# A change to a kernel

A Trainium2 kernel in Tile for eight cores. Each change is traced through the code before it is run; then its result is given, and at the end why.

## The inputs

From the reference program:

~~~python
kernel_name = 'mk_seq_preln_d1_jaxref_r8_8495e8'
~~~

The reference program's inputs, by name, type and shape, before any split over the cores:

~~~text
L0_attn_x: bfloat16 [4, 1024, 256]
L0_attn_z: bfloat16 [4, 256, 256]
L0_attn_W_bc: bfloat16 [128, 256]
L0_attn_W_dt: bfloat16 [256, 64]
L0_attn_b_dt: bfloat16 [256]
L0_attn_A_log: bfloat16 [256, 32]
L0_attn_D_param: bfloat16 [256]
L0_ffn_conv_w: bfloat16 [256, 2]
L0_ffn_Wq: bfloat16 [256, 128]
L0_ffn_Wk: bfloat16 [256, 128]
L0_ffn_Wv: bfloat16 [256, 256]
L0_ffn_Wg: bfloat16 [256, 256]
L0_ffn_router_w: bfloat16 [16, 16, 2]
L0_ffn_Wout: bfloat16 [256, 256]
~~~

## The kernel

This version passes the check below. Lines that stand in the diff are not repeated here, as marked.

~~~python
import math
from contextlib import ExitStack
import concourse.bass as bass
from concourse import mybir
F32 = mybir.dt.float32
BF = mybir.dt.bfloat16
HF = mybir.dt.float16
OP = mybir.AluOpType
ACT = mybir.ActivationFunctionType
AX = mybir.AxisListType
ENG = mybir.EngineType
GROUPS = [list(range(8))]
EPS = 1e-5
NG = 32
ZP = 128
def input_shard_spec():
    return {
        "L0_attn_x": (("core_a", "core_b"), None, None),
        "L0_attn_W_dt": ("hbm", None),
        "L0_attn_b_dt": ("hbm",),
        "L0_attn_A_log": ("hbm", None),
        "L0_attn_D_param": ("hbm",),
    }
def kernel(tc, ins, outs):
    nc = tc.nc
    V, S, G, T = nc.vector, nc.scalar, nc.gpsimd, nc.tensor
    out = outs[0]
    x = ins["L0_attn_x"]
    with ExitStack() as st:
        P = st.enter_context(tc.tile_pool(name="cst", bufs=1))
        PS = st.enter_context(tc.tile_pool(name="ps", bufs=1, space=bass.MemoryType.PSUM))
        early = st.enter_context(ExitStack())
        F = early.enter_context(tc.tile_pool(name="front", bufs=1))
        L = early.enter_context(tc.tile_pool(name="loop", bufs=3))
# ... lines 35 to 60 stand in the diff
        wdt = F.tile([128, 64], BF, name="wdt")
        alog = F.tile([32, 128], BF, name="alog")
        bdr = F.tile([128, 2, 128], BF, name="bdr")
        nc.sync.dma_start(out=wbc[:], in_=ins["L0_attn_W_bc"][:, :])
        nc.scalar.dma_start(out=wdt[:], in_=ins["L0_attn_W_dt"][:, :])
        for j in range(4):
            (nc.sync if j % 2 == 0 else nc.scalar).dma_start(
                out=xb[:, 2 * j : 2 * j + 2], in_=xr[:, 2 * j : 2 * j + 2]
            )
        nc.scalar.dma_start(
            out=bdr[:, 0], in_=ins["L0_attn_b_dt"][:].unsqueeze(0).broadcast_to([128, 128])
        )
        nc.sync.dma_start(
            out=alog[:], in_=ins["L0_attn_A_log"][:, :].flatten().rearrange("(g p) -> g p", p=128)
        )
# ... lines 76 to 85 stand in the diff
        G.memset(zer[:], 0.0)
        for t in (idb, idf):
            G.memset(t[:], 0.0)
            G.affine_select(
                out=t[:], in_=t[:], compare_op=OP.not_equal, fill=1.0, base=0,
# ... lines 91 to 96 stand in the diff
        G.memset(sel[:], 1.0)
        G.affine_select(
            out=sel[:], in_=sel[:], compare_op=OP.is_ge, fill=0.0, base=0,
            pattern=[[-32, 4]], channel_multiplier=1,
        )
        G.affine_select(
            out=sel[:], in_=sel[:], compare_op=OP.is_ge, fill=0.0, base=31,
            pattern=[[32, 4]], channel_multiplier=-1,
        )
        NW = 4
        ws_ = [F.tile([128, 1026], HF, name=f"w{i}") for i in range(NW)]
        for i in range(NW):
            G.memset(ws_[i][:, 0:1], 0.0)
        idr = F.tile([128, 32, 4, 32], HF, name="idr")
        def fill_idr(eng, i, n):
            o_ = idr[:, i : i + n].rearrange("p g d n -> p (g d) n")
            i_ = idh[:, 4 * i : 4 * i + 4 * n].unsqueeze(2).broadcast_to([128, 4 * n, 32])
            (eng.copy if eng is S else eng.tensor_copy)(out=o_, in_=i_)
        fill_idr(G, 0, 4)
        wsum = F.tile([128, 1], F32, name="wsum")
        V.tensor_reduce(out=wsum[:], in_=wbc[:], axis=AX.X, op=OP.add)
        V.tensor_scalar(out=wsum[:], in0=wsum[:], scalar1=1.0 / 256, scalar2=None, op0=OP.mult)
# ... lines 119 to 125 stand in the diff
        T.transpose(pw[0:64, 0:128], wdt[:], idb[:])
        wdtT = F.tile([64, 128], F32, name="wdtT")
        V.tensor_copy(out=wdtT[:], in_=pw[0:64, 0:128])
        for k in range(2):
            T.transpose(pc[:, 512 + 128 * k : 640 + 128 * k], wcf[:, 128 * k : 128 * k + 128], idf[:])
        for k in range(2):
            T.matmul(
                pc[:, 128 * k : 128 * k + 128], wcf[0:64, 128 * k : 128 * k + 128], wdtT[:],
                start=True, stop=True,
            )
        wall = F.tile([128, 2, 2, 192], HF, name="wall")
        ptv = pc[:, 512:768].rearrange("p (k n) -> p k n", k=2)[:, :, 64:128]
# ... lines 138 to 145 stand in the diff
                out=wrep[:, k],
                in_=wall[:, k // 2, k % 2, 128:192].rearrange("p (s n) -> p s n", s=2)
                .unsqueeze(2).broadcast_to([128, 2, 4, 32]),
            )
        pk = PS.tile([128, 2, 1024], BF, name="pk", tag="p0")
        xT = F.tile([128, 2, 1024], BF, name="xT")
        for c in range(8):
            for k in range(2):
                T.transpose(pk[:, k, 128 * c : 128 * c + 128], xb[:, c, 128 * k : 128 * k + 128], idb[:])
            if c % 2 == 1:
                S.copy(out=xT[:, :, 128 * (c - 1) : 128 * (c + 1)], in_=pk[:, :, 128 * (c - 1) : 128 * (c + 1)])
        T.transpose(pw[:, 1024:1056], alog[:], idb[0:32, 0:32])
# ... lines 158 to 174 stand in the diff
            n = 0
            for a in range(2):
                for k in range(2):
                    T.matmul(
                        o, xT[:, k, 128 * c : 128 * c + 128], wall[:, a, k], start=(n == 0), stop=(n == 3),
                        skip_group_check=True,
                    )
                    n += 1
        pB = pair(0, "pB")
        for r in range(2):
            for k in range(4):
                T.matmul(
                    pB[:, 512 * r : 512 * r + 512], wrep[:, k, 0].rearrange("p c n -> p (c n)"),
                    xT[:, k % 2, 512 * r : 512 * r + 512], start=(k == 0), stop=(k == 3),
                )
        def pdv(c, lo, hi):
            return pd[c // 4][:, (c // 2) % 2, 192 * (c % 2) + lo : 192 * (c % 2) + hi]
        zd = F.tile([128, 8, 128], F32, name="zd")
        d32 = F.tile([128, 8, 128], F32, name="d32")
        xcr = F.tile([128, 8, 128], F32, name="xcr")
        dth = F.tile([128, 8, 128], HF, name="dth")
        duh = F.tile([128, 8, 128], HF, name="duh")
        S.preload_act_table(ACT.Softplus)
        for h in range(2):
            for c in range(4 * h, 4 * h + 4):
                V.scalar_tensor_tensor(
                    out=zd[:, c], in0=pdv(c, 0, 128), scalar=rstd[:, c : c + 1], in1=bdr[:, 0],
                    op0=OP.mult, op1=OP.add,
# ... lines 203 to 210 stand in the diff
        bct = F.tile([128, 8, 64], F32, name="bct")
        tab = F.tile([128, 2, 1024], HF, name="tab")
        ptr_ = pair(1, "ptr", HF)
        dtT = F.tile([128, 1024], HF, name="dtT")
        duT = F.tile([128, 1024], HF, name="duT")
        for h in range(2):
            cs = slice(4 * h, 4 * h + 4)
            V.tensor_copy(out=dth[:, cs], in_=d32[:, cs])
            V.tensor_tensor(out=duh[:, cs], in0=d32[:, cs], in1=xcr[:, cs], op=OP.mult)
            for c in range(4 * h, 4 * h + 4):
                T.transpose(ptr_[:, 128 * c : 128 * c + 128], dth[:, c], idh[:])
            for c in range(4 * h, 4 * h + 4):
                T.transpose(ptr_[:, 1024 + 128 * c : 1152 + 128 * c], duh[:, c], idh[:])
            V.tensor_copy(out=dtT[:, 512 * h : 512 * h + 512], in_=ptr_[:, 512 * h : 512 * h + 512])
            V.tensor_copy(out=duT[:, 512 * h : 512 * h + 512], in_=ptr_[:, 1024 + 512 * h : 1536 + 512 * h])
        S.copy(out=tab[:, 0], in_=pB[:])
        for i in range(2):
            S.copy(
# ... lines 229 to 234 stand in the diff
            nc.sync.dma_start(
                out=dubs[g][:], in_=duT[4 * g : 4 * g + 4].unsqueeze(1).broadcast_to([4, 32, 1024])
            )
        npb = [0]
        def bcast(src, g, name):
            pb = pair((3, 2, 1)[npb[0] % 3], name)
            npb[0] += 1
            for r in range(2):
                T.matmul(
                    pb[:, 512 * r : 512 * r + 512], idr[:, g].rearrange("p d n -> p (d n)"),
                    src[:, 512 * r : 512 * r + 512], start=True, stop=True,
                )
            return pb
        def decay(g):
            pb = bcast(dtT, g, "pb")
            ats[g] = L.tile([128, 1024], HF, name="at")
            S.activation(ats[g][:], pb[:], ACT.Exp, scale=aneg[:, g : g + 1])
        def inject(g):
            G.tensor_tensor(out=ws_[g % NW][:, 1:1025], in0=tab[:, 0], in1=dubs[g][:], op=OP.mult)
        def scan(g):
            kt = L.tile([128, 1024], HF, name="kt")
            V.tensor_tensor_scan(
                out=kt[:], data0=ws_[g % NW][:, 0:1024], data1=ats[g][:], initial=0.0, op0=OP.add, op1=OP.mult
            )
            z = L.tile([128, 1024], HF, name="z")
            zs[g] = z
            zp = ZP if g < NG - 2 else 0
            V.tensor_tensor(out=z[:, zp:], in0=kt[:, zp:], in1=tab[:, 1, zp:], op=OP.mult)
            if zp:
                G.tensor_tensor(out=z[:, 0:zp], in0=kt[:, 0:zp], in1=tab[:, 1, 0:zp], op=OP.mult)
        load_du(1)
        load_du(2)
        fill_idr(G, 4, 4)
        decay(0)
        pdu = bcast(duT, 0, "pdu")
        V.tensor_tensor(out=ws_[0][:, 1:1025], in0=pdu[:], in1=tab[:, 0], op=OP.mult)
        pC = pair(0, "pC")
        for r in range(2):
            for k in range(4):
                T.matmul(
                    pC[:, 512 * r : 512 * r + 512], wrep[:, k, 1].rearrange("p c n -> p (c n)"),
                    xT[:, k % 2, 512 * r : 512 * r + 512], start=(k == 0), stop=(k == 3),
                )
        S.copy(out=tab[:, 1], in_=pC[:])
        inject(1)
        decay(1)
        yp = pair(0, "yp")
        for r in range(2):
            T.matmul(
                yp[:, 512 * r : 512 * r + 512], zer[:, 0:128], zer[:], start=True, stop=False, skip_group_check=True
# ... lines 285 to 318 stand in the diff
            if g + 2 < NG:
                decay(g + 2)
                inject(g + 2)
            scan(g)
            own(g)
            for c in range(8):
                ol = slice(128 * c + 4 * g, 128 * c + 4 * g + 4)
                T.matmul(
                    yp[:, ol], zs[g][:, 128 * c : 128 * c + 128], sel[:], start=False, stop=False,
                    skip_group_check=True,
                )
# ... lines 330 to 351 stand in the diff
            )
# ... lines 353 to 597 stand in the diff
~~~

## The check

Each version is built for the chip and then run in the instruction-level simulator with its race detector on. The run must end, and the outputs must be finite and agree with the reference within bounds. A version can fail by a data race, a semaphore race, a deadlock, NaN or inf, wrong values, a read of memory that it has not written, or a refusal by the build. The simulator fills memory that was never written with NaN and refuses most reads of bytes that still belong to an earlier tile. Tile gives a tile its slot at its first write; tiles of one tag take their slots in the order in which the code first writes them, while other ready work may be reordered; a deadlock over slots is found when the kernel is built.

## Change 1, to the kernel above

~~~diff
--- before.py
+++ after.py
@@ -35,26 +35,38 @@
         st.enter_context(tc.manual_schedule(engines={ENG.PE, ENG.Activation, ENG.DVE, ENG.Pool, ENG.SP}))
         def pair(i, name, dt=F32):
             return PS.tile([128, 1024 if dt == F32 else 2048], dt, name=name, tag=f"p{i}")
-        def rsqrt(out_, var_, n, name):
-            v = P.tile([128, n], F32, name=f"v_{name}")
-            y = P.tile([128, n], F32, name=f"y_{name}")
-            a = P.tile([128, n], F32, name=f"a_{name}")
+        def rsqrt_steps(pool, out_, var_, n, name):
+            v = pool.tile([128, n], F32, name=f"v_{name}")
+            y = pool.tile([128, n], F32, name=f"y_{name}")
+            a = pool.tile([128, n], F32, name=f"a_{name}")
             i32 = mybir.dt.int32
             V.tensor_scalar(out=v[:], in0=var_, scalar1=EPS, scalar2=None, op0=OP.add)
+            yield
             V.tensor_scalar(
                 out=a[:].bitcast(i32), in0=v[:].bitcast(i32), scalar1=1, scalar2=None,
                 op0=OP.logical_shift_right,
             )
+            yield
             V.tensor_scalar(
                 out=y[:].bitcast(i32), in0=a[:].bitcast(i32), scalar1=-1, scalar2=0x5F3759DF,
                 op0=OP.mult, op1=OP.add,
             )
+            yield
             for it in range(2):
                 V.tensor_tensor(out=a[:], in0=y[:], in1=y[:], op=OP.mult)
+                yield
                 V.scalar_tensor_tensor(out=a[:], in0=a[:], scalar=-0.5, in1=v[:], op0=OP.mult, op1=OP.mult)
+                yield
                 V.scalar_tensor_tensor(
                     out=out_ if it == 1 else y[:], in0=a[:], scalar=1.5, in1=y[:], op0=OP.add, op1=OP.mult
                 )
+                yield
+        def rsqrt(*args):
+            for _ in rsqrt_steps(*args):
+                pass
+        yrecv = P.tile([128, 8, 128], F32, name="yrecv")
+        PIECES = ((0, 2), (2, 3), (3, 4))
+        evs = [P.tile([128, 8, 256 * (b - a)], BF, name=f"ev{a}") for a, b in PIECES]
         xb = P.tile([128, 8, 256], BF, name="xb")
         xr = x[0].rearrange("(c p) d -> p c d", p=128)
         wbc = F.tile([128, 256], BF, name="wbc")
@@ -76,10 +88,6 @@
         nc.sync.dma_start(
             out=bdr[:, 1], in_=ins["L0_attn_D_param"][:].unsqueeze(0).broadcast_to([128, 128])
         )
-        def kload(name, key, n):
-            t = P.tile([128, 2, n], BF, name=name)
-            nc.sync.dma_start(out=t[:], in_=ins[key][:, :].rearrange("(k p) n -> p k n", p=128))
-            return t
         idb = F.tile([128, 128], BF, name="idb")
         idf = P.tile([128, 128], F32, name="idf")
         zer = F.tile([128, 512], HF, name="zer")
@@ -91,6 +99,9 @@
                 pattern=[[-1, 128]], channel_multiplier=1,
             )
         off = (V.partition_id() % 2) * 128
+        off_g = (G.partition_id() % 2) * 128
+        off_s = (S.partition_id() % 2) * 128
+        S.preload_act_table_set("natural_log_exp_and_others")
         idh = P.tile([128, 128], HF, name="idh")
         V.tensor_copy(out=idh[:], in_=idb[:])
         sel = P.tile([128, 4], HF, name="sel")
@@ -119,7 +130,7 @@
         wcf = F.tile([128, 256], F32, name="wcf")
         V.tensor_scalar(out=wcf[:], in0=wbc[:], scalar1=wsum[:], scalar2=None, op0=OP.subtract)
         warm = pair(3, "warm")
-        for i in range(10):
+        for i in range(5):
             T.matmul(warm[:, 0:512], zer[:, 0:128], zer[:], start=True, stop=True)
         pw = pair(1, "pw", BF)
         pc = pair(2, "pc")
@@ -138,8 +149,26 @@
         pcv = pc[:, 0:256].rearrange("p (k n) -> p k n", k=2)
         S.copy(out=wall[:, 0, :, 128:192], in_=ptv)
         S.copy(out=wall[:, 0, :, 0:128], in_=pcv)
+        st6 = F.tile([128, 8, 6], F32, name="st6")
+        mv = F.tile([128, 8, 2], F32, name="mv")
+        v8 = F.tile([128, 8], F32, name="v8")
+        lv = F.tile([128, 8], F32, name="lv")
+        rstd = P.tile([128, 8], F32, name="rstd")
+        r2 = F.tile([128, 8], F32, name="r2")
+        std = F.tile([128, 8], F32, name="std")
+        nmean = F.tile([128, 8], F32, name="nmean")
+        def stats(cs):
+            for c in cs:
+                V.bn_stats(out=st6[:, c], in_=xb[:, c])
+                if c:
+                    V.bn_aggr(out=mv[:, c - 1], in_=st6[:, c - 1])
+        stats((0, 1, 2, 3))
         V.tensor_tensor(out=wall[:, 1, :, 0:128], in0=pcv, in1=wall[:, 0, :, 0:128], op=OP.subtract)
         V.tensor_tensor(out=wall[:, 1, :, 128:192], in0=ptv, in1=wall[:, 0, :, 128:192], op=OP.subtract)
+        stats((4, 5, 6, 7))
+        V.bn_aggr(out=mv[:, 7], in_=st6[:, 7])
+        V.tensor_scalar(out=v8[:], in0=mv[:, :, 1], scalar1=EPS, scalar2=None, op0=OP.add)
+        V.tensor_scalar(out=nmean[:], in0=mv[:, :, 0], scalar1=-1.0, scalar2=None, op0=OP.mult)
         wrep = F.tile([128, 4, 2, 4, 32], HF, name="wrep")
         for k in range(4):
             G.tensor_copy(
@@ -158,17 +187,9 @@
         aneg = P.tile([128, 32], F32, name="aneg")
         S.activation(aneg[:], pw[:, 1024:1056], ACT.Exp)
         S.mul(out=aneg[:], in_=aneg[:], mul=-1.0)
-        st6 = F.tile([128, 8, 6], F32, name="st6")
-        mv = F.tile([128, 8, 2], F32, name="mv")
-        rstd = P.tile([128, 8], F32, name="rstd")
-        r2 = F.tile([128, 8], F32, name="r2")
-        nmean = F.tile([128, 8], F32, name="nmean")
-        for c in range(8):
-            V.bn_stats(out=st6[:, c], in_=xb[:, c])
-            V.bn_aggr(out=mv[:, c], in_=st6[:, c])
-        rsqrt(rstd[:], mv[:, :, 1], 8, "ln1")
-        V.tensor_tensor(out=r2[:], in0=rstd[:], in1=rstd[:], op=OP.mult)
-        V.tensor_scalar(out=nmean[:], in0=mv[:, :, 0], scalar1=-1.0, scalar2=None, op0=OP.mult)
+        S.activation(lv[:], v8[:], ACT.Ln)
+        S.activation(rstd[:], lv[:], ACT.Exp, scale=-0.5)
+        S.activation(r2[:], lv[:], ACT.Exp, scale=-1.0)
         pd = [PS.tile([128, 2, 512], F32, name=f"pd{i}", tag=f"p{2 + i}") for i in range(2)]
         for c in range(8):
             o = pd[c // 4][:, (c // 2) % 2, 192 * (c % 2) : 192 * (c % 2) + 192]
@@ -203,8 +224,8 @@
                 )
             S.activation(d32[:, 4 * h : 4 * h + 4], zd[:, 4 * h : 4 * h + 4], ACT.Softplus)
         for c in range(8):
-            V.tensor_scalar(
-                out=xcr[:, c], in0=xb[:, c, bass.ds(off, 128)], scalar1=nmean[:, c : c + 1],
+            G.tensor_scalar(
+                out=xcr[:, c], in0=xb[:, c, bass.ds(off_g, 128)], scalar1=nmean[:, c : c + 1],
                 scalar2=r2[:, c : c + 1], op0=OP.add, op1=OP.mult,
             )
         S.preload_act_table(ACT.Exp)
@@ -229,6 +250,9 @@
                 out=bct[:, 4 * i : 4 * i + 4].rearrange("p (b c) n -> p b c n", b=2),
                 in_=pd[i][:, :, 0:384].rearrange("p b (c n) -> p b c n", c=2)[:, :, :, 128:192],
             )
+        cc = st.enter_context(
+            tc.collective(replica_groups=GROUPS, shared_outs=[yrecv[:]] + [e[:] for e in evs], sems=4)
+        )
         dubs, ats, zs = {}, {}, {}
         def load_du(g):
             dubs[g] = L.tile([128, 1024], HF, name="dub", bufs=4)
@@ -285,34 +309,82 @@
             )
         xce = F.tile([128, 8, 128], F32, name="xce")
         due = F.tile([128, 8, 128], F32, name="due")
+        xst = F.tile([128, 8, 128], F32, name="xst")
         gbc = F.tile([128, 8, 32], F32, name="gbc")
         gt_ = F.tile([128, 8], F32, name="gt_")
         def own(step):
             if step == 0:
                 V.tensor_tensor(out=gbc[:], in0=bct[:, :, 0:32], in1=bct[:, :, 32:64], op=OP.mult)
                 V.tensor_reduce(out=gt_[:], in_=gbc[:], axis=AX.X, op=OP.add)
+                V.tensor_tensor(out=std[:], in0=v8[:], in1=rstd[:], op=OP.mult)
             elif 1 <= step < 5:
                 cs = slice(2 * step - 2, 2 * step)
                 G.tensor_tensor(out=due[:, cs], in0=d32[:, cs], in1=xcr[:, cs], op=OP.mult)
             elif 5 <= step < 9:
                 for c in (2 * step - 10, 2 * step - 9):
                     S.mul(out=due[:, c], in_=due[:, c], mul=gt_[:, c : c + 1])
-                    S.activation(
-                        xce[:, c], xb[:, c, bass.ds(off_s, 128)], ACT.Identity, bias=nmean[:, c : c + 1]
-                    )
+                    S.mul(out=xce[:, c], in_=xcr[:, c], mul=v8[:, c : c + 1])
             elif 9 <= step < 13:
                 cs = slice(2 * step - 18, 2 * step - 16)
                 G.tensor_tensor(
                     out=xce[:, cs], in0=xce[:, cs], in1=bdr[:, 1].unsqueeze(1).broadcast_to([128, 2, 128]),
                     op=OP.mult,
                 )
+                for c in (2 * step - 18, 2 * step - 17):
+                    S.mul(out=xst[:, c], in_=xb[:, c, bass.ds(off_s, 128)], mul=std[:, c : c + 1])
             elif 13 <= step < 21:
                 c = step - 13
                 sl = slice(128 * c, 128 * c + 128)
-                T.matmul(yp[:, sl], idf[:], due[:, c], start=False, stop=False, skip_group_check=True)
-                T.matmul(yp[:, sl], idf[:], xce[:, c], start=False, stop=False, skip_group_check=True)
-        off_s = (S.partition_id() % 2) * 128
-        wk = wv = None
+                for t in (due, xce, xst):
+                    T.matmul(yp[:, sl], idf[:], t[:, c], start=False, stop=False, skip_group_check=True)
+        wk = P.tile([128, 2, 128], BF, name="wk")
+        wv = P.tile([128, 2, 256], BF, name="wv")
+        wq = P.tile([128, 2, 128], BF, name="wq")
+        wg = P.tile([128, 2, 256], BF, name="wg")
+        wo = P.tile([128, 2, 256], BF, name="wo")
+        rw = P.tile([128, 256, 2], BF, name="rw")
+        cwb = P.tile([128, 2, 2], BF, name="cwb")
+        cwf = P.tile([128, 2, 2], F32, name="cwf")
+        wgp = P.tile([128, 2, 16, 16], BF, name="wgp")
+        wkr = P.tile([128, 4, 2, 128], HF, name="wkr")
+        wkl = P.tile([128, 4, 2, 128], HF, name="wkl")
+        rc = P.tile([128, 3, 64, 4], F32, name="rc")
+        rs = P.tile([128, 3, 64, 4], F32, name="rs")
+        xr_ = P.tile([128, 3, 32, 2, 4], F32, name="xr_")
+        mask = P.tile([128, 4, 4, 16], F32, name="mask")
+        def wload(t, key):
+            nc.sync.dma_start(out=t[:], in_=ins[key][:, :].rearrange("(k p) n -> p k n", p=128))
+        def load_ffn_a():
+            wload(wk, "L0_ffn_Wk")
+            wload(wv, "L0_ffn_Wv")
+            nc.sync.dma_start(
+                out=rw[:].rearrange("p d r -> p (d r)"),
+                in_=ins["L0_ffn_router_w"][:, :, :].flatten().unsqueeze(0).broadcast_to([128, 512]),
+            )
+            nc.sync.dma_start(out=cwb[:], in_=ins["L0_ffn_conv_w"][:, :].rearrange("(k p) r -> p k r", p=128))
+        def load_ffn_b():
+            wload(wq, "L0_ffn_Wq")
+            wload(wg, "L0_ffn_Wg")
+            wop = ins["L0_ffn_Wout"][:, :].rearrange("(h e) n -> e h n", e=16)
+            for k in range(2):
+                nc.sync.dma_start(out=wo[:, k], in_=wop[8 * k : 8 * k + 8])
+        def prep_steps():
+            S.copy(out=cwf[:], in_=cwb[:])
+            yield
+            S.copy(out=wkr[:, 0], in_=wk[:])
+            yield
+            for k in range(2):
+                S.copy(out=wgp[:, k], in_=wg[:, k].rearrange("p (h e) -> p e h", e=16))
+                yield
+            wk3 = wk[:].rearrange("p k (h i) -> p (k h) i", i=4)
+            for dl in range(3):
+                for i in range(4):
+                    ang = (dl + 1) / 10000.0 ** (i / 4.0)
+                    S.mul(out=rc[:, dl, :, i], in_=wk3[:, :, i], mul=math.cos(ang))
+                    yield
+                    S.mul(out=rs[:, dl, :, i], in_=wk3[:, :, i], mul=math.sin(ang))
+                    yield
+        prep = prep_steps()
         for g in range(NG):
             if g + 3 < NG:
                 load_du(g + 3)
@@ -330,22 +402,12 @@
             if 1 <= g and 8 + 4 * (g - 1) < 32:
                 fill_idr(S, 8 + 4 * (g - 1), 4)
             if g == 2:
-                wk = kload("wk", "L0_ffn_Wk", 128)
-                wv = kload("wv", "L0_ffn_Wv", 256)
-                rw = P.tile([128, 256, 2], BF, name="rw")
-                nc.sync.dma_start(
-                    out=rw[:].rearrange("p d r -> p (d r)"),
-                    in_=ins["L0_ffn_router_w"][:, :, :].flatten().unsqueeze(0).broadcast_to([128, 512]),
-                )
+                load_ffn_a()
             if g == 4:
-                wq = kload("wq", "L0_ffn_Wq", 128)
-                wg = kload("wg", "L0_ffn_Wg", 256)
-                wo = kload("wo", "L0_ffn_Wout", 256)
-                cw = P.tile([128, 256, 2], BF, name="cw")
-                nc.sync.dma_start(
-                    out=cw[:].rearrange("p d r -> p (d r)"),
-                    in_=ins["L0_ffn_conv_w"][:, :].flatten().unsqueeze(0).broadcast_to([128, 512]),
-                )
+                load_ffn_b()
+            if g >= 12:
+                for _ in range(2):
+                    next(prep, None)
         for r in range(2):
             T.matmul(
                 yp[:, 512 * r : 512 * r + 512], zer[:, 0:128], zer[:], start=False, stop=True, skip_group_check=True
@@ -353,245 +415,312 @@
         S.preload_act_table(ACT.Silu)
         ysend = P.tile([128, 8, 128], F32, name="ysend")
         for c in range(8):
-            V.scalar_tensor_tensor(
-                out=ysend[:, c], in0=yp[:, 128 * c : 128 * c + 128], scalar=rstd[:, c : c + 1],
-                in1=xb[:, c, bass.ds(off, 128)], op0=OP.mult, op1=OP.add,
-            )
+            o_, i_ = ysend[:, c], yp[:, 128 * c : 128 * c + 128]
+            if c % 2 == 0:
+                V.tensor_scalar(out=o_, in0=i_, scalar1=rstd[:, c : c + 1], scalar2=None, op0=OP.mult)
+            else:
+                S.mul(out=o_, in_=i_, mul=rstd[:, c : c + 1])
+        inc = cc.remote_dma_broadcast_einops(
+            yrecv[:], ysend[:], remote_sem=cc.sems[0], rearrange="R P S F -> S P R F"
+        )
+        cc.wait_inc(cc.sems[0], inc, acquire=[yrecv[:]])
+        x1 = yrecv[:].rearrange("p (l f) d -> p l (f d)", l=4)
         early.close()
         Q = st.enter_context(tc.tile_pool(name="tail", bufs=1, reuse_waits="tile"))
-        yrecv = Q.tile([128, 8, 128], F32, name="yrecv")
-        evs = [Q.tile([128, 8, 512], BF, name=f"ev{i}") for i in range(2)]
-        cc = st.enter_context(
-            tc.collective(replica_groups=GROUPS, shared_outs=[yrecv[:], evs[0][:], evs[1][:]], sems=3)
-        )
-        inc = cc.remote_dma_broadcast_einops(
-            yrecv[:], ysend[:], remote_sem=cc.sems[0], rearrange="R P S F -> S P R F"
-        )
-        cc.wait_inc(cc.sems[0], inc, acquire=[yrecv[:]])
-        x1 = yrecv[:].rearrange("p (l f) d -> p l (f d)", l=4)
-        rot = P.tile([128, 3, 2, 4], F32, name="rot")
+        BK = [pair(i, f"bk{i}") for i in range(4)]
+        def bank(i):
+            return BK[i // 2][:, 512 * (i % 2) : 512 * (i % 2) + 512]
+        for _ in range(34):
+            T.matmul(bank(4), idh[:], wkr[:, :, 0], start=True, stop=True)
+        for _ in prep:
+            pass
         for dl in range(3):
-            for i in range(4):
-                ang = (dl + 1) / 10000.0 ** (i / 4.0)
-                G.memset(rot[:, dl, 0, i : i + 1], math.cos(ang))
-                G.memset(rot[:, dl, 1, i : i + 1], math.sin(ang))
-        BK = [pair(i, f"bk{i}") for i in range(4)]
-        def bank(i, name):
-            return BK[i // 2][:, 512 * (i % 2) : 512 * (i % 2) + 512]
-        wkr = Q.tile([128, 4, 2, 128], HF, name="wkr")
-        wkl = Q.tile([128, 4, 2, 128], HF, name="wkl")
-        G.tensor_copy(out=wkr[:, 0], in_=wk[:])
-        for dl in range(3):
-            xc = Q.tile([128, 32, 2, 4], F32, name=f"xc{dl}", tag="xc")
-            xs_ = Q.tile([128, 32, 2, 4], F32, name=f"xs{dl}", tag="xs")
-            cb = rot[:, dl, 0].unsqueeze(1).broadcast_to([128, 64, 4])
-            sb = rot[:, dl, 1].unsqueeze(1).broadcast_to([128, 64, 4])
-            wk3 = wk[:].rearrange("p k (h i) -> p (k h) i", i=4)
-            G.tensor_tensor(out=xc[:].rearrange("p h r i -> p (h r) i"), in0=wk3, in1=cb, op=OP.mult)
-            G.tensor_tensor(out=xs_[:].rearrange("p h r i -> p (h r) i"), in0=wk3, in1=sb, op=OP.mult)
-            xr_ = Q.tile([128, 32, 2, 4], F32, name=f"xr{dl}", tag="xr")
-            G.tensor_tensor(out=xr_[:, :, 0], in0=xc[:, :, 0], in1=xs_[:, :, 1], op=OP.add)
-            G.tensor_tensor(out=xr_[:, :, 1], in0=xc[:, :, 1], in1=xs_[:, :, 0], op=OP.subtract)
-            xf = xr_[:].rearrange("p h r i -> p (h r i)")
+            c4 = rc[:, dl].rearrange("p (h r) i -> p h r i", r=2)
+            s4 = rs[:, dl].rearrange("p (h r) i -> p h r i", r=2)
+            G.tensor_tensor(out=xr_[:, dl, :, 0], in0=c4[:, :, 0], in1=s4[:, :, 1], op=OP.add)
+            G.tensor_tensor(out=xr_[:, dl, :, 1], in0=c4[:, :, 1], in1=s4[:, :, 0], op=OP.subtract)
+            xf = xr_[:, dl].rearrange("p h r i -> p (h r i)")
             hf = wkr[:, dl + 1].rearrange("p k n -> p (k n)")
-            G.tensor_copy(out=hf, in_=xf)
+            S.copy(out=hf, in_=xf)
             G.tensor_tensor(out=wkl[:, dl + 1].rearrange("p k n -> p (k n)"), in0=xf, in1=hf, op=OP.subtract)
+        G.memset(mask[:], 0.0)
+        for l in range(4):
+            G.memset(mask[:, l, 0 : l + 1], 1.0)
         rd = Q.tile([128, 256], F32, name="rd")
         V.tensor_tensor(out=rd[:], in0=rw[:, :, 0], in1=rw[:, :, 1], op=OP.subtract)
         wvr = Q.tile([128, 2, 256], F32, name="wvr")
         V.tensor_tensor(out=wvr[:], in0=wv[:], in1=rd[:].unsqueeze(1).broadcast_to([128, 2, 256]), op=OP.mult)
         wdf = Q.tile([128, 2, 16], F32, name="wdf")
+        wvm = Q.tile([128, 32], F32, name="wvm")
+        wv3 = wv[:].rearrange("p k (h e) -> p (k h) e", e=16)
+        V.tensor_reduce(out=wvm[:], in_=wv3, axis=AX.X, op=OP.add)
         V.tensor_reduce(
             out=wdf[:].rearrange("p k h -> p (k h)"),
             in_=wvr[:].rearrange("p k (h e) -> p (k h) e", e=16), axis=AX.X, op=OP.add,
         )
+        V.tensor_scalar(out=wvm[:], in0=wvm[:], scalar1=1.0 / 16, scalar2=None, op0=OP.mult)
         wd = Q.tile([128, 2, 16], HF, name="wd")
         V.tensor_copy(out=wd[:], in_=wdf[:])
-        wvm = Q.tile([128, 32], F32, name="wvm")
-        wv3 = wv[:].rearrange("p k (h e) -> p (k h) e", e=16)
-        V.tensor_reduce(out=wvm[:], in_=wv3, axis=AX.X, op=OP.add)
-        V.tensor_scalar(out=wvm[:], in0=wvm[:], scalar1=1.0 / 16, scalar2=None, op0=OP.mult)
-        wvc = Q.tile([128, 2, 256], HF, name="wvc")
-        V.tensor_tensor(
-            out=wvc[:].rearrange("p k (h e) -> p (k h) e", e=16), in0=wv3,
-            in1=wvm[:].unsqueeze(2).broadcast_to([128, 32, 16]), op=OP.subtract,
-        )
-        cw0 = Q.tile([128, 256], BF, name="cw0")
-        cw1 = Q.tile([128, 256], BF, name="cw1")
-        G.tensor_copy(out=cw0[:], in_=cw[:, :, 0])
-        G.tensor_copy(out=cw1[:], in_=cw[:, :, 1])
+        wvc = Q.tile([128, 2, 16, 16], HF, name="wvc")
+        for k in range(2):
+            V.tensor_tensor(
+                out=wvc[:, k].rearrange("p e h -> p h e"), in0=wv3[:, 16 * k : 16 * k + 16],
+                in1=wvm[:, 16 * k : 16 * k + 16].unsqueeze(2).broadcast_to([128, 16, 16]), op=OP.subtract,
+            )
         s26 = Q.tile([128, 4, 6], F32, name="s26")
         mv2 = Q.tile([128, 4, 2], F32, name="mv2")
         rs2 = Q.tile([128, 4], F32, name="rs2")
+        nb2 = Q.tile([128, 4], F32, name="nb2")
         for l in range(4):
             V.bn_stats(out=s26[:, l], in_=x1[:, l])
-            V.bn_aggr(out=mv2[:, l], in_=s26[:, l])
-        rsqrt(rs2[:], mv2[:, :, 1], 4, "ln2")
+            if l:
+                V.bn_aggr(out=mv2[:, l - 1], in_=s26[:, l - 1])
+        V.bn_aggr(out=mv2[:, 3], in_=s26[:, 3])
+        rsqrt(Q, rs2[:], mv2[:, :, 1], 4, "ln2")
+        V.scalar_tensor_tensor(
+            out=nb2[:], in0=mv2[:, :, 0], scalar=-1.0, in1=rs2[:], op0=OP.mult, op1=OP.mult
+        )
         xn = Q.tile([128, 4, 256], F32, name="xn")
         for l in range(4):
-            V.tensor_scalar(
-                out=xn[:, l], in0=x1[:, l], scalar1=mv2[:, l, 0:1], scalar2=rs2[:, l : l + 1],
-                op0=OP.subtract, op1=OP.mult,
-            )
-        m0 = Q.tile([128, 3, 256], F32, name="m0")
-        xc_ = Q.tile([128, 4, 256], F32, name="xcv")
-        V.tensor_tensor(out=xc_[:], in0=xn[:], in1=cw1[:].unsqueeze(1).broadcast_to([128, 4, 256]), op=OP.mult)
-        G.tensor_tensor(out=m0[:], in0=xn[:, 0:3], in1=cw0[:].unsqueeze(1).broadcast_to([128, 3, 256]), op=OP.mult)
-        V.tensor_tensor(out=xc_[:, 1:4], in0=xc_[:, 1:4], in1=m0[:], op=OP.add)
-        xs = Q.tile([128, 4, 256], F32, name="xsl")
-        S.activation(xs[:].rearrange("p l d -> p (l d)"), xc_[:].rearrange("p l d -> p (l d)"), ACT.Silu)
-        ptr = [bank(0, "ptr0"), bank(1, "ptr1")]
-        xsT = Q.tile([128, 2, 2, 4, 128], HF, name="xsT")
+            if l in (1, 3):
+                S.activation(
+                    xn[:, l], x1[:, l], ACT.Identity, bias=nb2[:, l : l + 1], scale=rs2[:, l : l + 1]
+                )
+            else:
+                V.tensor_scalar(
+                    out=xn[:, l], in0=x1[:, l], scalar1=mv2[:, l, 0:1], scalar2=rs2[:, l : l + 1],
+                    op0=OP.subtract, op1=OP.mult,
+                )
+        m0 = Q.tile([128, 2, 384], F32, name="m0")
+        xcv = Q.tile([128, 2, 384], F32, name="xcv")
+        xs = Q.tile([128, 2, 512], F32, name="xs")
+        xsT = Q.tile([128, 2, 2, 512], HF, name="xsT")
+        for l in range(4):
+            for k in range(2):
+                T.transpose(
+                    bank(k)[:, 128 * l : 128 * l + 128], xn[:, l, 128 * k : 128 * k + 128], idf[:]
+                )
         for k in range(2):
-            for l in range(4):
-                T.transpose(ptr[k][:, 128 * l : 128 * l + 128], xs[:, l, 128 * k : 128 * k + 128], idf[:])
-            S.copy(out=xsT[:, 0, k].rearrange("p l t -> p (l t)"), in_=ptr[k][:])
-            V.tensor_tensor(
-                out=xsT[:, 1, k].rearrange("p l t -> p (l t)"), in0=ptr[k][:],
-                in1=xsT[:, 0, k].rearrange("p l t -> p (l t)"), op=OP.subtract,
-            )
-        pq = bank(4, "pq")
-        pkk = [bank(5, "pk0f"), bank(6, "pk1f"), bank(7, "pk2f")]
-        pv = [bank(2, "pv0"), bank(3, "pv1")]
-        pg = [bank(1, "pg0"), bank(0, "pg1")]
+            S.mul(out=m0[:, k], in_=bank(k)[:, 0:384], mul=cwf[:, k, 0:1])
+            V.scalar_tensor_tensor(
+                out=xcv[:, k], in0=bank(k)[:, 128:512], scalar=cwf[:, k, 1:2], in1=m0[:, k],
+                op0=OP.mult, op1=OP.add,
+            )
+        for k in range(2):
+            S.activation(xs[:, k, 0:128], bank(k)[:, 0:128], ACT.Silu, scale=cwf[:, k, 1:2])
+            S.activation(xs[:, k, 128:512], xcv[:, k], ACT.Silu)
+            V.tensor_copy(out=xsT[:, 0, k], in_=xs[:, k])
+            V.tensor_tensor(out=xsT[:, 1, k], in0=xs[:, k], in1=xsT[:, 0, k], op=OP.subtract)
         def proj(o, l, *terms):
             n, last = 0, 2 * len(terms) - 1
             for a, w_ in terms:
                 for k in range(2):
-                    T.matmul(o, xsT[:, a, k, l], w_[:, k], start=(n == 0), stop=(n == last), skip_group_check=True)
+                    T.matmul(
+                        o, xsT[:, a, k, 128 * l : 128 * l + 128], w_(k), start=(n == 0), stop=(n == last),
+                        skip_group_check=True,
+                    )
                     n += 1
-        pdl = pkk[1][:, 384:448]
+        pdl = bank(3)[:, 0:64]
         for l in range(4):
-            proj(pdl[:, 16 * l : 16 * l + 16], l, (0, wd))
+            proj(pdl[:, 16 * l : 16 * l + 16], l, (0, lambda k: wd[:, k]))
         for l in range(4):
-            proj(pq[:, 128 * l : 128 * l + 128], l, (0, wq), (1, wq))
-        kslot = {0: pkk[0][:, 0:512], 1: pkk[1][:, 0:384], 2: pkk[2][:, 0:256], 3: pkk[2][:, 256:384]}
-        for m in range(4):
-            for dl in range(4 - m):
-                terms = [(0, wkr[:, dl]), (1, wkr[:, dl])]
+            proj(
+                bank(2)[:, 128 * l : 128 * l + 128], l, (0, lambda k: wq[:, k]), (1, lambda k: wq[:, k])
+            )
+        for l in range(2):
+            for m in range(l + 1):
+                dl = l - m
+                terms = [(0, lambda k: wkr[:, dl, k]), (1, lambda k: wkr[:, dl, k])]
                 if dl:
-                    terms.append((0, wkl[:, dl]))
-                proj(kslot[m][:, 128 * dl : 128 * dl + 128], m, *terms)
+                    terms.append((0, lambda k: wkl[:, dl, k]))
+                proj(bank(4 + l)[:, 128 * m : 128 * m + 128], m, *terms)
         for l in range(4):
-            proj(pv[l // 2][:, 256 * (l % 2) : 256 * (l % 2) + 256], l, (0, wvc))
-        for l in range(4):
-            proj(pg[l // 2][:, 256 * (l % 2) : 256 * (l % 2) + 256], l, (0, wg))
+            proj(
+                bank(l // 2)[:, 256 * (l % 2) : 256 * (l % 2) + 256], l,
+                (0, lambda k: wvc[:, k].rearrange("p e h -> p (e h)")),
+            )
+        for l in range(2, 4):
+            for m in range(l + 1):
+                dl = l - m
+                terms = [(0, lambda k: wkr[:, dl, k]), (1, lambda k: wkr[:, dl, k])]
+                if dl:
+                    terms.append((0, lambda k: wkl[:, dl, k]))
+                proj(bank(4 + l)[:, 128 * m : 128 * m + 128], m, *terms)
         q = Q.tile([128, 4, 128], F32, name="q")
-        S.activation(q[:].rearrange("p l d -> p (l d)"), pq[:], ACT.Silu)
         th = Q.tile([128, 64], F32, name="th")
+        vv = Q.tile([128, 4, 256], HF, name="vv")
+        sg = Q.tile([128, 4, 256], HF, name="sg")
         S.activation(th[:], pdl, ACT.Abs)
         S.activation(th[:], th[:], ACT.Tanh, scale=0.5)
-        vv = Q.tile([128, 4, 256], HF, name="vv")
+        S.activation(q[:].rearrange("p l d -> p (l d)"), bank(2), ACT.Silu)
         for i in range(2):
-            S.copy(out=vv[:, 2 * i : 2 * i + 2].rearrange("p l d -> p (l d)"), in_=pv[i][:])
-        sg = Q.tile([128, 4, 256], HF, name="sg")
-        for i in range(2):
-            S.activation(sg[:, 2 * i : 2 * i + 2].rearrange("p l d -> p (l d)"), pg[i][:], ACT.Silu)
+            S.copy(out=vv[:, 2 * i : 2 * i + 2].rearrange("p l d -> p (l d)"), in_=bank(i))
         rt = Q.tile([128, 4, 16], F32, name="rt")
+        eq = Q.tile([128, 4, 4, 16], F32, name="eq")
+        cnt = Q.tile([128, 4, 16], F32, name="cnt")
+        inv = Q.tile([128, 4, 16], F32, name="inv")
+        ws = Q.tile([128, 4, 16], F32, name="ws")
+        ew = Q.tile([128, 4, 4, 16], F32, name="ew")
         V.tensor_scalar(out=rt[:].rearrange("p l h -> p (l h)"), in0=pdl, scalar1=0.0, scalar2=None, op0=OP.is_ge)
-        eq = Q.tile([128, 10, 16], F32, name="eq")
-        base = {0: 0, 1: 4, 2: 7, 3: 9}
-        for m in range(4):
-            n = 4 - m
-            V.tensor_tensor(
-                out=eq[:, base[m] : base[m] + n], in0=rt[:, m:4],
-                in1=rt[:, m : m + 1].broadcast_to([128, n, 16]), op=OP.is_equal,
-            )
-        cnt = Q.tile([128, 4, 16], F32, name="cnt")
-        G.tensor_copy(out=cnt[:], in_=eq[:, 0:4])
-        G.tensor_tensor(out=cnt[:, 1:4], in0=cnt[:, 1:4], in1=eq[:, 4:7], op=OP.add)
-        G.tensor_tensor(out=cnt[:, 2:4], in0=cnt[:, 2:4], in1=eq[:, 7:9], op=OP.add)
-        G.tensor_tensor(out=cnt[:, 3:4], in0=cnt[:, 3:4], in1=eq[:, 9:10], op=OP.add)
-        inv = Q.tile([128, 4, 16], F32, name="inv")
+        V.tensor_tensor(
+            out=eq[:], in0=rt[:].unsqueeze(1).broadcast_to([128, 4, 4, 16]),
+            in1=rt[:].unsqueeze(2).broadcast_to([128, 4, 4, 16]), op=OP.is_equal,
+        )
+        G.tensor_tensor(out=eq[:], in0=eq[:], in1=mask[:], op=OP.mult)
+        G.tensor_tensor(out=cnt[:], in0=eq[:, :, 0], in1=eq[:, :, 1], op=OP.add)
+        G.tensor_tensor(out=inv[:], in0=eq[:, :, 2], in1=eq[:, :, 3], op=OP.add)
+        G.tensor_tensor(out=cnt[:], in0=cnt[:], in1=inv[:], op=OP.add)
         V.reciprocal(out=inv[:], in_=cnt[:])
-        ws = Q.tile([128, 4, 16], F32, name="ws")
         V.scalar_tensor_tensor(
             out=ws[:], in0=th[:].rearrange("p (l h) -> p l h", l=4), scalar=1.0, in1=inv[:], op0=OP.add, op1=OP.mult
         )
-        ew = Q.tile([128, 10, 16], F32, name="ew")
-        for m in range(4):
-            n = 4 - m
-            G.tensor_tensor(
-                out=ew[:, base[m] : base[m] + n], in0=eq[:, base[m] : base[m] + n], in1=ws[:, m:4], op=OP.mult
-            )
-        prod = Q.tile([128, 10, 128], F32, name="prod")
-        qk = Q.tile([128, 10, 16], F32, name="qk")
-        wgt = Q.tile([128, 10, 16], HF, name="wgt")
-        po = [bank(4, "po0"), bank(5, "po1")]
-        wvt = Q.tile([128, 10, 256], HF, name="wvt")
-        for m in range(4):
-            n = 4 - m
-            b0 = base[m]
+        G.tensor_tensor(
+            out=ew[:], in0=eq[:], in1=ws[:].unsqueeze(2).broadcast_to([128, 4, 4, 16]), op=OP.mult
+        )
+        prod = Q.tile([128, 4, 4, 128], F32, name="prod")
+        qk = Q.tile([128, 4, 4, 16], F32, name="qk")
+        wgt = Q.tile([128, 4, 4, 16], HF, name="wgt")
+        wvt = Q.tile([128, 10, 16, 16], HF, name="wvt")
+        sq = Q.tile([128, 4, 256], F32, name="sq")
+        var = Q.tile([128, 4, 16], F32, name="var")
+        rso = Q.tile([128, 4, 16], HF, name="rso")
+        grs = Q.tile([128, 4, 16, 16], HF, name="grs")
+        gt = Q.tile([128, 4, 256], HF, name="gt")
+        gT = Q.tile([128, 4, 2, 128], HF, name="gT")
+        fin = Q.tile([128, 1024], BF, name="fin")
+        def po(l, n=1):
+            return BK[0][:, 256 * l : 256 * (l + n)]
+        def scores(l):
+            n = l + 1
             V.tensor_tensor(
-                out=prod[:, b0 : b0 + n].rearrange("p a d -> p (a d)"), in0=kslot[m],
-                in1=q[:, m:4].rearrange("p a d -> p (a d)"), op=OP.mult,
+                out=prod[:, l, 0:n], in0=bank(4 + l)[:, 0 : 128 * n].rearrange("p (m d) -> p m d", d=128),
+                in1=q[:, l : l + 1].broadcast_to([128, n, 128]), op=OP.mult,
             )
             V.tensor_reduce(
-                out=qk[:, b0 : b0 + n].rearrange("p a h -> p (a h)"),
-                in_=prod[:, b0 : b0 + n].rearrange("p a (h e) -> p (a h) e", e=8), axis=AX.X, op=OP.add,
-            )
+                out=qk[:, l, 0:n].rearrange("p m h -> p (m h)"),
+                in_=prod[:, l, 0:n].rearrange("p m (h e) -> p (m h) e", e=8), axis=AX.X, op=OP.add,
+            )
+        def mix(l):
+            n = l + 1
+            b0 = l * (l + 1) // 2
             V.scalar_tensor_tensor(
-                out=wgt[:, b0 : b0 + n], in0=qk[:, b0 : b0 + n], scalar=0.5 * 8.0 ** -0.5,
-                in1=ew[:, b0 : b0 + n], op0=OP.mult, op1=OP.mult,
-            )
-            eng = G if m == 0 else V
-            for dl in range(n):
-                eng.tensor_tensor(
-                    out=wvt[:, b0 + dl].rearrange("p (h e) -> p h e", e=16),
-                    in0=vv[:, m].rearrange("p (h e) -> p h e", e=16),
-                    in1=wgt[:, b0 + dl].unsqueeze(2).broadcast_to([128, 16, 16]), op=OP.mult,
-                )
+                out=wgt[:, l, 0:n], in0=qk[:, l, 0:n], scalar=0.5 * 8.0 ** -0.5, in1=ew[:, l, 0:n],
+                op0=OP.mult, op1=OP.mult,
+            )
+            V.tensor_tensor(
+                out=wvt[:, b0 : b0 + n],
+                in0=vv[:, 0:n].rearrange("p m (e h) -> p m e h", h=16),
+                in1=wgt[:, l, 0:n].unsqueeze(2).broadcast_to([128, n, 16, 16]), op=OP.mult,
+            )
+            for m in range(n):
+                T.matmul(
+                    po(l), idh[:], wvt[:, b0 + m].rearrange("p e h -> p (e h)"), start=(m == 0), stop=(m == l),
+                    skip_group_check=True,
+                )
+            S.activation(sq[:, l], po(l), ACT.Square, scale=0.25)
+        def variance(l):
+            V.tensor_reduce(
+                out=var[:, l], in_=sq[:, l].rearrange("p (e h) -> p h e", h=16), axis=AX.X, op=OP.add
+            )
+        def norm_steps(i):
+            return rsqrt_steps(
+                Q, rso[:, 2 * i : 2 * i + 2].rearrange("p l h -> p (l h)"),
+                var[:, 2 * i : 2 * i + 2].rearrange("p l h -> p (l h)"), 32, f"ln3{i}",
+            )
+        def gate(l0, n):
+            V.tensor_tensor(
+                out=grs[:, l0 : l0 + n], in0=sg[:, l0 : l0 + n].rearrange("p l (e h) -> p l e h", h=16),
+                in1=rso[:, l0 : l0 + n].unsqueeze(2).broadcast_to([128, n, 16, 16]), op=OP.mult,
+            )
+            V.tensor_tensor(
+                out=gt[:, l0 : l0 + n].rearrange("p l d -> p (l d)"), in0=po(l0, n),
+                in1=grs[:, l0 : l0 + n].rearrange("p l e h -> p (l e h)"), op=OP.mult,
+            )
+        def send(i):
+            a, b = PIECES[i]
+            inc = cc.remote_dma_broadcast_einops(
+                evs[i][:], fin[:, 256 * a : 256 * b], remote_sem=cc.sems[1 + i], repeat="R p f -> S p R f"
+            )
+            cc.wait_inc(cc.sems[1 + i], inc, acquire=[evs[i][:]])
+            for l in range(a, b):
+                (nc.sync if l % 2 == 0 else nc.scalar).dma_start(
+                    out=out[l].rearrange("(c p) d -> p c d", p=128),
+                    in_=evs[i][:, :, 256 * (l - a) : 256 * (l - a) + 256],
+                )
+        scores(0)
+        scores(1)
         for l in range(4):
-            o = po[l // 2][:, 256 * (l % 2) : 256 * (l % 2) + 256]
-            for m in range(l, -1, -1):
-                T.matmul(o, idh[:], wvt[:, base[m] + l - m], start=(m == l), stop=(m == 0), skip_group_check=True)
-        sq = Q.tile([128, 4, 256], F32, name="sq")
-        var = Q.tile([128, 64], F32, name="var")
-        rso = Q.tile([128, 64], F32, name="rso")
-        on = Q.tile([128, 4, 256], F32, name="on")
-        gt = Q.tile([128, 4, 256], HF, name="gt")
-        for i in range(2):
-            S.activation(sq[:, 2 * i : 2 * i + 2].rearrange("p l d -> p (l d)"), po[i][:], ACT.Square, scale=0.25)
-            V.tensor_reduce(
-                out=var[:, 32 * i : 32 * i + 32],
-                in_=sq[:, 2 * i : 2 * i + 2].rearrange("p l (h e) -> p (l h) e", e=16), axis=AX.X, op=OP.add,
-            )
-        rsqrt(rso[:], var[:], 64, "ln3")
-        for i in range(2):
+            proj(
+                BK[1][:, 256 * l : 256 * l + 256], l, (0, lambda k: wgp[:, k].rearrange("p e h -> p (e h)"))
+            )
+        S.activation(sg[:, 0:2].rearrange("p l d -> p (l d)"), bank(2), ACT.Silu)
+        S.activation(sg[:, 2:4].rearrange("p l d -> p (l d)"), bank(3), ACT.Silu)
+        mix(0)
+        mix(1)
+        scores(2)
+        variance(0)
+        variance(1)
+        steps = norm_steps(0)
+        next(steps)
+        next(steps)
+        mix(2)
+        for _ in range(2):
+            next(steps)
+        n = 4
+        V.tensor_tensor(
+            out=prod[:, 3], in0=bank(7).rearrange("p (m d) -> p m d", d=128),
+            in1=q[:, 3:4].broadcast_to([128, n, 128]), op=OP.mult,
+        )
+        next(steps)
+        V.tensor_reduce(
+            out=qk[:, 3].rearrange("p m h -> p (m h)"),
+            in_=prod[:, 3].rearrange("p m (h e) -> p (m h) e", e=8), axis=AX.X, op=OP.add,
+        )
+        next(steps)
+        next(steps)
+        mix(3)
+        for _ in steps:
+            pass
+        gate(0, 2)
+        pgt = pair(2, "pgt", HF)
+        pf = pair(3, "pf")
+        def finish(l0, n, eng):
+            for l in range(l0, l0 + n):
+                for k in range(2):
+                    c0 = 256 * l + 128 * k
+                    T.transpose(pgt[:, c0 : c0 + 128], gt[:, l, 128 * k : 128 * k + 128], idh[:])
+            o_ = gT[:, l0 : l0 + n].rearrange("p l k t -> p (l k t)")
+            i_ = pgt[:, 256 * l0 : 256 * (l0 + n)]
+            if eng is S:
+                S.copy(out=o_, in_=i_)
+            else:
+                V.tensor_copy(out=o_, in_=i_)
+            for l in range(l0, l0 + n):
+                for k in range(2):
+                    T.matmul(
+                        pf[:, 256 * l : 256 * l + 256], gT[:, l, k], wo[:, k], start=(k == 0), stop=(k == 1),
+                        skip_group_check=True,
+                    )
+        def add(l0, n):
             V.tensor_tensor(
-                out=on[:, 2 * i : 2 * i + 2].rearrange("p l (h e) -> p (l h) e", e=16),
-                in0=po[i][:].rearrange("p (h e) -> p h e", e=16),
-                in1=rso[:, 32 * i : 32 * i + 32].unsqueeze(2).broadcast_to([128, 32, 16]), op=OP.mult,
-            )
-            V.tensor_tensor(
-                out=gt[:, 2 * i : 2 * i + 2], in0=on[:, 2 * i : 2 * i + 2], in1=sg[:, 2 * i : 2 * i + 2], op=OP.mult
-            )
-        pgt = pair(3, "pgt", HF)
-        gT = Q.tile([128, 4, 2, 128], HF, name="gT")
-        for l in range(4):
-            for k in range(2):
-                c0 = 256 * l + 128 * k
-                T.transpose(pgt[:, c0 : c0 + 128], gt[:, l, 128 * k : 128 * k + 128], idh[:])
-        V.tensor_copy(out=gT[:, 0:2].rearrange("p l k t -> p (l k t)"), in_=pgt[:, 0:512])
-        S.copy(out=gT[:, 2:4].rearrange("p l k t -> p (l k t)"), in_=pgt[:, 512:1024])
-        pf = [bank(0, "pf0"), bank(1, "pf1")]
-        fin = Q.tile([128, 1024], BF, name="fin")
-        for l in range(4):
-            o = pf[l // 2][:, 256 * (l % 2) : 256 * (l % 2) + 256]
-            for k in range(2):
-                T.matmul(o, gT[:, l, k], wo[:, k], start=(k == 0), stop=(k == 1), skip_group_check=True)
-        for i in range(2):
-            V.tensor_tensor(
-                out=fin[:, 512 * i : 512 * i + 512], in0=pf[i][:],
-                in1=x1[:, 2 * i : 2 * i + 2].rearrange("p l d -> p (l d)"), op=OP.add,
-            )
-        for i in range(2):
-            inc = cc.remote_dma_broadcast_einops(
-                evs[i][:], fin[:, 512 * i : 512 * i + 512], remote_sem=cc.sems[1 + i], repeat="R p f -> S p R f"
-            )
-            cc.wait_inc(cc.sems[1 + i], inc, acquire=[evs[i][:]])
-            for l in range(2):
-                (nc.sync if l == 0 else nc.scalar).dma_start(
-                    out=out[2 * i + l].rearrange("(c p) d -> p c d", p=128),
-                    in_=evs[i][:, :, 256 * l : 256 * l + 256],
-                )
+                out=fin[:, 256 * l0 : 256 * (l0 + n)], in0=pf[:, 256 * l0 : 256 * (l0 + n)],
+                in1=x1[:, l0 : l0 + n].rearrange("p l d -> p (l d)"), op=OP.add,
+            )
+        finish(0, 2, S)
+        variance(2)
+        variance(3)
+        steps = norm_steps(1)
+        for _ in range(6):
+            next(steps)
+        add(0, 2)
+        send(0)
+        for _ in steps:
+            pass
+        gate(2, 1)
+        finish(2, 1, S)
+        gate(3, 1)
+        finish(3, 1, V)
+        add(2, 1)
+        send(1)
+        add(3, 1)
+        send(2)
~~~

### Trace

1. The diff, hunk by hunk.
   - Lines 35-60: `rsqrt` becomes the generator `rsqrt_steps(pool, ...)`; `yrecv` and three `evs` move into pool P.
   - 76-99: `kload` goes; `off_g`, `off_s` and an activation-set preload arrive.
   - 119-174: fewer warm-up matmuls; the statistics and `nmean` move earlier; `v8` is new; `rstd` and `r2` come from Ln and Exp.
   - 203: `xcr` moves to GpSimd.
   - 229: the collective opens earlier, with `sems=4`.
   - 285-351: `own` uses `xcr`, `v8`, `std`, `xst`; the FFN weight tiles, in P as before, are made ahead of the scan loop; `prep_steps` runs inside the scan loop.
   - 353-597: the tail is rewritten: 34 warm-up matmuls, `wkr`/`wkl` fill, transposed convolution, per-row scores, interleaved norms, three sends.

2. Does the new `own` give the same sum? Write v for `v8`. `rstd` = exp(-0.5 ln v), `r2` = 1/v, `xcr` = (x-mean)/v. `S.mul(out=xce[:, c], in_=xcr[:, c], mul=v8[:, c : c + 1])` restores x-mean. `std` = v·rstd, so `xst`·rstd = x·v·rstd² = x. The final multiply by `rstd` therefore replaces the removed residual operand.
   `std` is written in step 0 and first read in step 9; `due`, `xce` and `xst` are complete by step 12 and are first read in step 13. Closed by those step bounds.

3. Do the moved statistics read unwritten bytes? `stats((0,1,2,3))` aggregates columns 0-2, the second call aggregates 3-6, and `V.bn_aggr(out=mv[:, 7], ...)` supplies column 7, all before `v8` reads `mv[:, :, 1]`. Closed.

4. Are the moved operands legal for their engines? `G.tensor_scalar` for `xcr` reads `xb`, `nmean`, `r2`, all SBUF. The later GpSimd lines on `eq`, `cnt`, `xr_`, `wkl` also name SBUF tiles only. The Trainium skill's PSUM page bars GpSimd from PSUM, and none of these touches it. In `scores`, `xcv` and `gate`, VectorE takes one PSUM tensor input and one from SBUF; scalars do not count. Closed.

5. Does `prep` finish before its readers? It yields 1 (`cwf`) + 1 (`wkr[:, 0]`) + 2 (`wgp`) + 24 (`rc`, `rs`) = 28 times. From g=12 to g=31 there are 20 trips with two `next` calls, 40 in all. At g=12, `cwf` and `wkr[:, 0]` are written; the remainder finishes by g=25. Their loads are issued at g=2 and g=4. The later `for _ in prep` does nothing. What `prep` writes in `wkr` is only this:
   `S.copy(out=wkr[:, 0], in_=wk[:])`.
   The tile is `[128, 4, 2, 128]`, so that covers index 0 of the second dimension, both k: 256 of 1024 half-precision elements per partition.

6. What do the tail warm-up matmuls read? The line is
   `T.matmul(bank(4), idh[:], wkr[:, :, 0], start=True, stop=True)`.
   `wkr[:, :, 0]` has shape [128, 4, 128]: it takes every dl and k=0, 512 columns, matching the 512 columns of `bank(4)`. Had the index been `wkr[:, 0]`, it would be 256 columns. Columns 0-127 of the operand are written by step 5; columns 128-511 are `wkr[:, 1, 0]`, `wkr[:, 2, 0]`, `wkr[:, 3, 0]`.

7. Who writes dl=1, 2, 3 before that? The only writer is
   `hf = wkr[:, dl + 1]...` with `S.copy(out=hf, in_=xf)`,
   which stands after the 34 matmuls in the code. A matmul traced earlier cannot depend on a later write; the later copy instead waits for the earlier read. `manual_schedule` also names PE and Activation. The tile has its slot since the copy of `wkr[:, 0]`, so no slot problem hides this, but 384 of 512 columns were never written.

8. Could those bytes have been written under another name? `wkr` is new in pool P, which has `bufs=1` and stays open from the start; the name has no earlier tile printed and the early pools are still open when it is first written. So the bytes are fresh and hold the simulator's NaN. With the identity as stationary operand, even one NaN in a column makes the column NaN in PSUM.

9. Would the NaN reach an output? `bank(4)` is later written by `proj(bank(4 + l)[:, 128 * m ...])` for l=0 on columns 0-127 with `start=True`, an overwrite. `scores(0)` reads only `0 : 128 * n` with n=1. `pgt` reuses tag p2 and is written by transposes before its reads. So the junk never reaches `out`; the fault is the read itself.

10. Remaining places: late-bound lambdas. `lambda k: wkr[:, dl, k]` is called inside `proj` before `dl` changes. Closed.

11. Layout: `wvc`, `wgp` and `sg` order columns as (e h). `wo[:, k]` takes `wop[8 * k : 8 * k + 8]`, rows e then h, so 128 partitions match column 128k+16(e-8k)+h of `gt`. Closed.

12. PSUM reuse: `po(l)` lies in banks 0 and 1, freed by the copies of `vv`; gate projections fill banks 2 and 3 after `pdl` and `q` are read. `pgt` follows the reads of banks 4, 5 and `pf` follows the read of `bank(7)` in the code. Each accumulation group closes before the next opens in its bank. No slot waits on a later instruction. Same-bank accesses are ordered by Tile's bank tracking.

13. Generators: `rsqrt_steps` yields 3+6 = 9 times. For `norm_steps(0)` the code takes 2+2+1+2 = 7, then exhausts it before `gate(0, 2)`. For the second, six steps and then the remainder precede `gate(2, 1)`. Closed.

14. Semaphores: `cc.sems[0]` serves `yrecv` and `cc.sems[1 + i]` serves pieces 0 to 2, four in all, matching `sems=4`. Widths 512, 256, 256 match `PIECES`.

15. Weighing: arithmetic, slots and semaphores close. The warm-up matmul reads `wkr[:, 1:4, 0]` before its only writer, on every schedule. The first failure expected is a read of memory never written, which may instead be reported as NaN in the matmul; a pass remains possible only if a harmless NaN inside PSUM is tolerated.

Verdict before the run: it reads memory that it has not written, or goes out of bounds (chance of passing: 14 in 100).

### Result

The version read memory that it had not written, or went out of bounds.

~~~text
concourse.bass_interp.WorkerFailure: Worker process crashed during simulation: 1 (exit code 1), 2 (exit code 1), 3 (exit code 1), 4 (exit code 1), 5 (exit code 1), 6 (exit code 1), 7 (exit code 1), 8 (exit code 1)
Worker 1 raised RuntimeError: Attempt to read data for sbuf tensor wkr_396 (id: 67) accessed memory that's partially uninitialized
(The other workers' errors are in this exception's `raised`, and on stderr.)
~~~

## Trying a fix

Step 7 already found this: `wkr_396` is the tile `wkr`, and the partially uninitialized read is the warm-up operand `wkr[:, :, 0]`, of which only dl=0 is written by then. A repair that keeps the warm-up matmuls at 512 columns needs 512 finite columns written earlier. `wv`, loaded at g=2 into pool P, supplies them; a memset of `wkr` would add work for discarded products.

~~~diff
--- before.py
+++ after.py
@@ -432,5 +432,5 @@
             return BK[i // 2][:, 512 * (i % 2) : 512 * (i % 2) + 512]
         for _ in range(34):
-            T.matmul(bank(4), idh[:], wkr[:, :, 0], start=True, stop=True)
+            T.matmul(bank(4), idh[:], wv[:].rearrange("p k n -> p (k n)"), start=True, stop=True)
         for _ in prep:
             pass
~~~

`wload(wv, "L0_ffn_Wv")` fills both halves of `wv`, 2 x 256 = 512 columns, so all 34 warm-up matmuls read written bytes and fill `bank(4)` exactly. No memory is added. Half-precision `idh` against a BF operand is the same mix that `proj` uses with `wq`. The product is overwritten before it is read. What remains is a fault in the rewritten tail that the crash hid, such as wrong values or a race. Chance of passing: 78 in 100.

The patched version passed the check.

The pass confirms that the uninitialized read was the one fault the check met, and shows the mixed half-precision and BF operands accepted; the patched version was not run on a chip. The patch cures the read and keeps all 34 warm-up matmuls at 512 columns. It gives up no part of the change. Placing the loop after the `wkr` fill would also put every write before the read (not run), but the matmuls would then wait for GpSimd and ScalarE.

## Why change 1 failed

The rule that decides the case is the check's own: a matmul's operand slice must be written in full before it is read, even if the product is discarded. Before the change no warm-up matmul stood in the tail, and each read of `wkr` followed the copies that fill what it reads: the subtraction that makes `wkl` reads the slice `hf` just copied, and `proj` reads `wkr` after every `dl` is filled.

On a chip the result would likely be harmless (not run): `bank(4)` receives junk, which the printed code never reads, since `proj(...)` into columns 0-127 starts with `start=True`, which the Trainium skill's PSUM page gives as an overwrite, `scores(0)` reads only those columns, and `pgt` is written by transposes before its reads.

The trace in hindsight. Steps 6 and 7 decided it, and they hold. Step 9 rightly kept the junk out of `out`. Step 2 is wrong that `due` and `xce` are first read in step 13: `S.mul` already reads `due` in steps 5 to 8, and the GpSimd multiply reads `xce` in steps 9 to 12; only the matmuls first read them in step 13, so its conclusion stands. The last sentence of step 12 is too wide: within one tile, Tile's bank tracking orders accesses by two different engines, while two TensorE accesses to one bank have queue order only. Steps 12 and 14, on PSUM reuse and the semaphores, are borne out for the simulator by the patched version, which passed after a single line changed.

To carry over. When a dummy or warm-up matmul is added, check that every column its operand slice covers is already written at that point in the code, even if the result is discarded.
